# A change to a kernel

A Trainium2 kernel in raw Bass. Each change is traced through the code before it is run; then its result is given, and at the end why.

## The inputs

From the reference program:

~~~python
kernel_name = 'mk_conv_attn_hybrid_d2_conv_nchw128_r4_2dc75a'
~~~

The reference program's inputs, by name, type and shape:

~~~text
x: float32 [4, 32, 16, 16]
L0_conv_W_fc: float32 [32, 32]
L0_conv_b_fc: float32 [32]
L0_conv_gamma: float32 [32]
L0_conv_beta: float32 [32]
L1_ffn_sigma: float32 [16]
L1_ffn_phi: float32 [1024, 16]
L1_ffn_M_u: float32 [4, 3, 32, 32]
L1_ffn_M_phi_plus: float32 [4, 16, 32, 32]
L1_ffn_M_phi_minus: float32 [4, 16, 32, 32]
L1_ffn_log_weights: float32 [4]
L1_ffn_gumbel: float32 [4]
~~~

## The kernel

This version passes the check below.

~~~python
from contextlib import ExitStack
import numpy as np
import concourse.bass as bass
from concourse import mybir
ALU = mybir.AluOpType
ACT = mybir.ActivationFunctionType
F32 = mybir.dt.float32
F16 = mybir.dt.float16
I32 = mybir.dt.int32
AX_X = mybir.AxisListType.X
RMAX = bass.bass_isa.ReduceOp.max
B, C, T = 4, 32, 256
P = B * C
HT = T // 2
NX = 4
K = 16
NTAU = 3
PH = P // C
PA = P // C
NM = T // PH
NS = NM // PA
NG = 4
EG = C // NG
PAD = PH
BN_EPS = 1e-5
GN_EPS = 1e-5
LN_EPS = 1e-5
RADIUS2 = 16.0 ** 2
USCALE = 256.0
PTOP = 16.0
TINY = 1e-15
IDENT, CENTER, SAME_C, REP_K = (n * P for n in range(4))
SIGN = 4 * P
COL32 = SIGN + 2
BMASK = COL32 + B
NCONST = BMASK + B * 6
P_WT, P_BIAS, P_GAMMA, P_BETA, P_SIGMA, P_LOGW, P_GUMBEL = 0, P, P + 1, P + 2, P + 3, P + 4, P + 8
P_EXPERT = P_GUMBEL + NX
P_RANK = P_EXPERT + NX
NSMALL = P_RANK + NX
WARM_START, WARM_BN, WARM_Z, WARM_VAR = 7, 4, 4, 1
def stu_hybrid_kernel(nc, x, consts, small, mfilt, phi, mu, out):
    with ExitStack() as ctx:
        def sb(name, shape, dt=F32):
            return ctx.enter_context(nc.sbuf_tensor(name, shape, dt))
        sems = {}
        def sem(name):
            if name not in sems:
                sems[name] = ctx.enter_context(nc.semaphore("s_" + name))
            return sems[name]
        bank = [ctx.enter_context(nc.psum_tensor(f"bank{i}", [P, 512], F32)) for i in range(4)]
        quad = ctx.enter_context(nc.psum_tensor("quad", [P, 4, 512], F32))
        chainA, chainB, gbank = bank[0], bank[1], (bank[2][:, :], bank[3][:, :])
        x_sb = sb("x_sb", [P, T])
        cst = sb("cst", [P, NCONST])
        ident16 = sb("ident16", [P, P], F16)
        sml = sb("sml", [P, NSMALL])
        m_sb = sb("m_sb", [P, C * C])
        phi_sb = sb("phi_sb", [P, T])
        phis = sb("phis", [P, T])
        mu_sb = sb("mu_sb", [P, NX, C])
        mumix = sb("mumix", [P, NX, C])
        mtap = sb("mtap", [P, C])
        halfblk = sb("halfblk", [P, B, P], F16)
        hq = sb("hq", [P, 2, T], F16)
        busy = sb("busy", [P, 512], F16)
        spare = sb("spare", [P, 8])
        cover = sb("cover", [P, NX])
        mask0 = sb("mask0", [P, T + PH * PA])
        maskp = sb("maskp", [P, T])
        eps = sb("eps", [P, 4])
        lg = sb("lg", [P, 6 * NX])
        tiny = sb("tiny", [P, 32])
        wsum = sb("wsum", [P, 2, NX])
        rw = sb("rw", [P, P])
        amaxp = sb("amaxp", [P, 1])
        amaxm = sb("amaxm", [P, 2])
        rowmax = sb("rowmax", [P, 1])
        mumax = sb("mumax", [P, NX])
        gmaxp = sb("gmaxp", [P, 1])
        gmaxm = sb("gmaxm", [P, 2])
        mst = sb("mst", [P, C, C], F16)
        phst = sb("phst", [P, T], F16)
        gh = sb("gh", [P, NM, C], F16)
        gl = sb("gl", [P, NM, C], F16)
        g0 = sb("g0", [P, C])
        st = sb("st", [P, 8])
        h = sb("h", [P, T])
        blk = sb("blk", [P, B, T])
        hsq = sb("hsq", [P, T])
        thr = sb("thr", [P, 2, B])
        sqj = sb("sqj", [P, 2, T])
        hb = sb("hb", [P, T])
        hgraph = sb("hgraph", [P, B, 2, T])
        deg = sb("deg", [P, 2, B])
        rdeg = sb("rdeg", [P, 2, B])
        rdegb = sb("rdegb", [P, 2, B, C])
        rdegc = sb("rdegc", [P, T])
        xe = sb("xe", [P, 2, P])
        edgec = sb("edgec", [P, T])
        edget = sb("edget", [P, 2, B, C])
        conv = sb("conv", [P, T])
        bnst = sb("bnst", [P, B, 6])
        y = sb("y", [P, T])
        th = sb("th", [P, T])
        silu = sb("silu", [P, T])
        x1 = sb("x1", [P, T])
        wo = sb("wo", [P, T])
        xm = sb("xm", [P, T])
        sq = sb("sq", [P, T])
        std = sb("std", [P, 8])
        rstd = sb("rstd", [P, 8])
        rstdb = sb("rstdb", [P, 2, B, C])
        z = sb("z", [P, T])
        zt = sb("zt", [P, 2, B, C])
        e_sb = sb("e_sb", [P, B, 2, T])
        den = sb("den", [P, 2, B])
        o_sb = sb("o_sb", [P, T])
        t2 = sb("t2", [P, T])
        u32 = sb("u32", [P, T])
        u2 = sb("u2", [P, 2, PAD + T], F16)
        v2 = sb("v2", [P, 2, B, T], F16)
        yb = sb("yb", [P, B, T])
        res = sb("res", [P, T])
        ident = cst[:, IDENT:IDENT + P]
        logits, expl, soft, ranked, wts, onehot = (lg[:, n * NX:(n + 1) * NX] for n in range(6))
        lmax, lsum, smax, ws, sig, sc_m, isc, p2_m, sc_phi, p2_phi, lrec, bnd, fmax = \
            (tiny[:, n:n + 1] for n in range(13))
        mean, var, gstd, grstd = (st[:, n:n + 1] for n in range(4))
        bnaff = sb("bnaff", [P, 10])
        bstd, brstd, ba2, bb2, gamma2, beta2, nmean = (bnaff[:, n + 2:n + 3] for n in range(7))
        rs6 = sb("rs6", [P, 6])
        cs6 = sb("cs6", [P, 6])
        block = ctx.enter_context(nc.Block())
        mixbank = (gbank[0], quad[:, 1, :])
        gacc = (gbank[0], gbank[1], quad[:, 2, :], quad[:, 3, :])
        @block.sync
        def _(sp):
            sp.dma_start(x_sb[:, :], x).then_inc(sem("x_in"), 16)
            sp.dma_start(phi_sb[:, :], phi).then_inc(sem("phi_in"), 16)
            sp.dma_start(m_sb[:, :], mfilt).then_inc(sem("m_in"), 16)
            sp.dma_start(cst[:, :], consts).then_inc(sem("const_in"), 16)
            sp.dma_start(mu_sb[:, :, :], mu.rearrange("p (i f) -> p i f", i=NX)).then_inc(sem("mu_in"), 16)
            sp.wait_ge(sem("res"), 1)
            sp.dma_start(out, res[:, :]).then_inc(sem("out"), 16)
            sp.wait_ge(sem("out"), 16)
        @block.gpsimd
        def _(pool):
            step = [0]
            def link(ins):
                step[0] += 1
                ins.then_inc(sem("pool_step"), 1)
                pool.wait_ge(sem("pool_step"), step[0])
            link(pool.memset(halfblk[:, :, :], 0.0))
            for b in range(B):
                pool.memset(halfblk[32 * b:32 * b + 32, b, :], -0.5).then_inc(sem("halfblk"), 1)
            pool.wait_ge(sem("halfblk"), B)
            pool.memset(blk[:, :, :], 0.0).then_inc(sem("zero"), 1)
            pool.memset(u2[:, :, 0:PAD], 0.0).then_inc(sem("zero"), 1)
            pool.wait_ge(sem("amaxp"), 1)
            pool.wait_ge(sem("zero"), 2)
            pool.partition_all_reduce(gmaxp[:, :], amaxp[:, :], P, RMAX).then_inc(sem("gmaxp"), 1)
            pool.wait_ge(sem("small_in"), 16)
            pool.wait_ge(sem("h"), 1)
            pool.wait_ge(sem("gmaxp"), 1)
            pool.tensor_scalar(hb[:, :], h[:, :], sml[:, P_BIAS:P_BIAS + 1], 0.0, ALU.add, ALU.add)\
                .then_inc(sem("hb"), 1)
            pool.wait_ge(sem("const_in"), 16)
            pool.wait_ge(sem("scale_phi"), 1)
            pool.wait_ge(sem("hb"), 1)
            link(pool.tensor_scalar(phis[:, :], phi_sb[:, :], sc_phi, 0.0, ALU.mult, ALU.add))
            link(pool.tensor_tensor(phis[:, :].rearrange("p (m s) -> p m s", s=2),
                                    phis[:, :].rearrange("p (m s) -> p m s", s=2),
                                    cst[:, SIGN:SIGN + 2].unsqueeze(1).broadcast_to([P, HT, 2]), ALU.mult))
            link(pool.tensor_scalar(phst[:, :], phis[:, :], 1.0, 0.0, ALU.mult, ALU.add))
            for g in (1, 3):
                r = slice(32 * g, 32 * g + 32)
                pool.tensor_tensor(phst[r, :], phis[r, :], phst[r, :], ALU.subtract).then_inc(sem("phst"), 1)
            pool.wait_ge(sem("amaxm"), 2)
            pool.wait_ge(sem("phst"), 2)
            pool.partition_all_reduce(gmaxm[:, :], amaxm[:, :], P, RMAX).then_inc(sem("gmaxm"), 1)
            pool.wait_ge(sem("mu_in"), 16)
            pool.wait_ge(sem("wts"), 1)
            pool.wait_ge(sem("gmaxm"), 1)
            link(pool.tensor_tensor(mumix[:, :, :], mu_sb[:, :, :], wts.unsqueeze(2).broadcast_to([P, NX, C]),
                                    ALU.mult))
            link(pool.tensor_tensor(mumix[:, 0:2, :], mumix[:, 0:2, :], mumix[:, 2:4, :], ALU.add))
            link(pool.tensor_tensor(mtap[:, :], mumix[:, 0, :], mumix[:, 1, :], ALU.add))
            pool.wait_ge(sem("scale_m"), 1)
            link(pool.tensor_scalar(mtap[:, :], mtap[:, :], sc_m, 0.0, ALU.mult, ALU.add))
            link(pool.tensor_scalar(mtap[:, :], mtap[:, :], sc_phi, 0.0, ALU.mult, ALU.add))
            pool.wait_ge(sem("onehot"), 1)
            link(pool.tensor_scalar(cover[:, :], onehot, isc, 0.0, ALU.mult, ALU.add))
            for i in range(1, NX):
                link(pool.tensor_tensor(cover[:, i:i + 1], cover[:, i:i + 1], cover[:, i - 1:i], ALU.add))
            link(pool.memset(mask0[:, :], 0.0))
            for i in range(NX):
                lo = 0 if i == NX - 1 else T >> (i + 1)
                seg = mask0[:, lo:T >> i]
                pool.tensor_scalar(seg, seg, cover[:, i:i + 1], 0.0, ALU.add, ALU.add).then_inc(sem("mask"), 1)
            pool.wait_ge(sem("mask"), NX)
            for a in range(PA):
                r = slice(32 * a, 32 * a + 32)
                pool.tensor_scalar(maskp[r, :], mask0[r, PH * a:PH * a + T], 1.0, 0.0, ALU.mult, ALU.add)\
                    .then_inc(sem("mask"), 1)
            for q in range(NG):
                pool.wait_ge(sem(f"g_low{q}"), 1)
            pool.wait_ge(sem("mask"), NX + PA)
            link(pool.tensor_tensor(g0[:, :], gh[:, 0, :], gl[:, 0, :], ALU.add))
            link(pool.tensor_tensor(g0[:, :], g0[:, :], mtap[:, :], ALU.add))
            link(pool.tensor_scalar(gh[:, 0, :], g0[:, :], 1.0, 0.0, ALU.mult, ALU.add))
            pool.tensor_tensor(gl[:, 0, :], g0[:, :], gh[:, 0, :], ALU.subtract).then_inc(sem("g_ready"), 1)
        @block.scalar
        def _(act):
            act.dma_start(sml[:, :], small).then_inc(sem("small_in"), 16)
            loads = []
            def tables(func):
                loads.append(func)
                act.activation(spare[:, len(loads) - 1:len(loads)], eps[:, 0:1], func)
            def g_high(q):
                act.wait_ge(sem("g_psum"), q + 1)
                act.activation(gh[:, :, EG * q:EG * q + EG].rearrange("p m e -> p e m"),
                               gacc[q].rearrange("p (e m) -> p e m", e=EG), ACT.Copy)\
                   .then_inc(sem(f"g_high{q}"), 1)
            act.wait_ge(sem("eps"), 1)
            tables(ACT.Sqrt)
            act.wait_ge(sem("gn_mv"), 1)
            act.activation(gstd, var, ACT.Sqrt, bias=eps[:, 0:1]).then_inc(sem("gn_std"), 1)
            act.wait_ge(sem("small_in"), 16)
            act.activation(sig, sml[:, P_SIGMA:P_SIGMA + 1], ACT.Sqrt).then_inc(sem("sig"), 1)
            act.wait_ge(sem("sig"), 1)
            act.activation(sig, sig, ACT.Sqrt).then_inc(sem("sig"), 1)
            act.wait_ge(sem("h"), 1)
            act.activation(hq[:, 0, :], h[:, :], ACT.Square).then_inc(sem("hsq_high"), 1)
            act.activation(hsq[:, :], h[:, :], ACT.Square).then_inc(sem("hsq"), 1)
            act.wait_ge(sem("zero"), 1)
            for b in (2, 3):
                r = slice(32 * b, 32 * b + 32)
                act.activation(blk[r, b, :], h[r, :], ACT.Copy).then_inc(sem("blk_a"), 1)
            act.wait_ge(sem("logits"), 1)
            act.activation(expl, ranked, ACT.Exp, accum_out=lsum).then_inc(sem("expl"), 1)
            tables(ACT.Sqrt)
            act.wait_ge(sem("sqj_psum"), 1)
            act.activation(sqj[:, :, :], chainB[:, :].rearrange("p (b t) -> p b t", b=2), ACT.Copy, scale=-1.0)\
               .then_inc(sem("sqj"), 1)
            act.wait_ge(sem("xe_psum"), 1)
            act.activation(xe[:, :, :], gbank[1][:, 0:2 * P].rearrange("p (h f) -> p h f", h=2), ACT.Copy)\
               .then_inc(sem("xe"), 1)
            act.wait_ge(sem("const_in"), 16)
            act.activation(ident16[:, :], ident, ACT.Copy).then_inc(sem("ident16"), 1)
            act.wait_ge(sem("edge_psum"), 1)
            act.activation(edgec[:, :], chainA[:, 0:T], ACT.Copy).then_inc(sem("edgec"), 1)
            act.wait_ge(sem("rdegc_psum"), 1)
            act.activation(rdegc[:, :], chainA[:, 0:T], ACT.Copy).then_inc(sem("rdegc"), 1)
            for n in range(2):
                act.wait_ge(sem("mix_psum"), n + 1)
                act.activation(mst[:, 16 * n:16 * n + 16, :], mixbank[n].rearrange("p (e d) -> p e d", d=C),
                               ACT.Copy).then_inc(sem("mst_high"), 1)
            act.wait_ge(sem("bn_mv"), 1)
            act.activation(bstd, bnaff[:, 1:2], ACT.Sqrt, bias=eps[:, 1:2]).then_inc(sem("bn_std"), 1)
            tables(ACT.Exp)
            act.wait_ge(sem("halves"), 1)
            act.activation(th[:, :], conv[:, :], ACT.Tanh, scale=ba2, bias=bb2).then_inc(sem("th"), 1)
            tables(ACT.Sqrt)
            act.wait_ge(sem("xm_psum"), 1)
            act.activation(sq[:, :], quad[:, 0, 0:T], ACT.Square).then_inc(sem("sq"), 1)
            g_high(0)
            act.wait_ge(sem("var_psum"), 1)
            act.activation(std[:, :], chainA[:, T:T + 2 * B], ACT.Sqrt, bias=eps[:, 2:3]).then_inc(sem("std"), 1)
            tables(ACT.Exp)
            for b in (2, 3):
                act.wait_ge(sem("z"), 1)
                r = slice(32 * b, 32 * b + 32)
                act.activation(blk[r, b, :], z[r, :], ACT.Copy).then_inc(sem("blk_a"), 1)
            g_high(2)
            g_high(3)
            act.wait_ge(sem("zt_psum"), 1)
            act.activation(zt[:, :, :, :].rearrange("p h b c -> p (h b c)"), chainB[:, 0:T], ACT.Copy)\
               .then_inc(sem("zt"), 1)
            for b in range(B):
                act.wait_ge(sem("scores"), b + 1)
                for n in range(2):
                    act.activation(e_sb[:, b, n, :], quad[:, b, n * T:(n + 1) * T], ACT.Exp,
                                   accum_out=den[:, n, b:b + 1]).then_inc(sem("exp"), 1)
            act.wait_ge(sem("av"), 1)
            act.activation(o_sb[:, :], chainA[:, 0:T], ACT.Copy).then_inc(sem("o"), 1)
            tables(ACT.Sqrt)
            act.wait_ge(sem("xm_psum"), 2)
            act.activation(sq[:, :], quad[:, 0, 0:T], ACT.Square).then_inc(sem("sq"), 1)
            act.wait_ge(sem("var_psum"), 2)
            act.activation(std[:, :], chainA[:, T:T + 2 * B], ACT.Sqrt, bias=eps[:, 3:4], scale=USCALE ** -2)\
               .then_inc(sem("std"), 1)
            for bk in range(3):
                act.wait_ge(sem("v_psum"), bk + 1)
                act.activation(v2[:, bk // 2, 2 * (bk % 2):2 * (bk % 2) + 2, :],
                               quad[:, bk, :].rearrange("p (b t) -> p b t", b=2), ACT.Copy).then_inc(sem("v"), 1)
        @block.tensor
        def _(pe):
            def g_psum(n):
                pe.wait_ge(sem("phst"), 2)
                pe.wait_ge(sem("mst_low"), n // 2 + 1)
                for e in range(EG):
                    for q in range(PH):
                        mm = pe.matmul(gacc[n][32 * q:32 * q + 32, NM * e:NM * e + NM],
                                       mst[:, EG * n + e, :], phst[:, q:T:PH], start=True, stop=True)
                mm.then_inc(sem("g_psum"), 1)
            def keep_busy(dst, count):
                for _ in range(count):
                    pe.matmul(dst, busy[:, 0:P], busy[:, :], start=True, stop=True)
            def turn(dst, src, signal):
                for n in range(2):
                    mm = pe.transpose(dst[:, n * P:(n + 1) * P], src[:, n * P:(n + 1) * P], ident)
                mm.then_inc(sem(signal), 1)
            def turn_rows(dst, rows, signal):
                for n in range(2):
                    for b in range(B):
                        mm = pe.matmul(dst[32 * b:32 * b + 32, n * P:(n + 1) * P],
                                       rows[:, n * B + b:n * B + b + 1].broadcast_to([P, C]), ident,
                                       start=True, stop=True)
                mm.then_inc(sem(signal), 1)
            def gram(b, src, signal, nth):
                if nth == 0:
                    pe.wait_ge(sem("blk_v" if b < 2 else "blk_a"), b % 2 + 1)
                elif b == 1:
                    pe.wait_ge(sem("blk_v"), 3)
                else:
                    pe.wait_ge(sem("blk_a"), b + 1)
                    pe.wait_ge(sem(f"g_low{b}"), 1)
                for n in range(2):
                    mm = pe.matmul(quad[:, b, n * T:(n + 1) * T], blk[:, b, n * HT:(n + 1) * HT], src[:, :],
                                   start=True, stop=(nth == 1 or b >= 2))
                    if nth == 0 and b < 2:
                        if b == 0 and n == 0:
                            pe.wait_ge(sem("hsq_high"), 1)
                            pe.wait_ge(sem("hsq_low"), 1)
                            pe.wait_ge(sem("halfblk"), B)
                        for part in range(2):
                            mm = pe.matmul(quad[:, b, n * T:(n + 1) * T], halfblk[:, b, :], hq[:, part, :],
                                           start=False, stop=(part == 1))
                mm.then_inc(sem(signal), 1)
            def mix(n):
                pe.matmul(mixbank[n], rw[:, :], m_sb[:, 512 * n:512 * n + 512], start=True, stop=True)\
                  .then_inc(sem("mix_psum"), 1)
            def edge_sums(b):
                pe.wait_ge(sem("compare"), 2 * b + 2)
                for n in range(2):
                    mm = pe.matmul(chainA[32 * b:32 * b + 32, 0:T], xe[:, n, 32 * b:32 * b + 32], hgraph[:, b, n, :],
                                   start=(n == 0), stop=(n == 1))
                return mm
            pe.wait_ge(sem("busy"), 1)
            keep_busy(gbank[1], WARM_START)
            pe.wait_ge(sem("h"), 1)
            gram(0, h, "gram", 0)
            for n in range(2):
                for part in range(2):
                    mm = pe.matmul(gbank[0][:, n * B:(n + 1) * B], hq[:, part, n * HT:(n + 1) * HT],
                                   halfblk[:, :, 0], start=(part == 0), stop=(part == 1))
            mm.then_inc(sem("sqi_psum"), 1)
            gram(1, h, "gram", 0)
            for b in (2, 3):
                for part in range(2):
                    mm = pe.matmul(chainB[:, (b - 2) * T:(b - 1) * T], halfblk[:, b, :], hq[:, part, :],
                                   start=(part == 0), stop=(part == 1))
            mm.then_inc(sem("sqj_psum"), 1)
            gram(2, h, "gram", 0)
            pe.wait_ge(sem("small_in"), 16)
            for n in range(2):
                mm = pe.matmul(gbank[1][:, n * P:(n + 1) * P], h[:, n * HT:(n + 1) * HT], sml[:, P_WT:P_WT + P],
                               start=True, stop=True)
            mm.then_inc(sem("xe_psum"), 1)
            gram(3, h, "gram", 0)
            pe.wait_ge(sem("xe"), 1)
            for b in range(B):
                mm = edge_sums(b)
            mm.then_inc(sem("edge_psum"), 1)
            pe.wait_ge(sem("const_in"), 16)
            pe.wait_ge(sem("edgec"), 1)
            turn(chainB, edgec, "edget_psum")
            pe.wait_ge(sem("rdeg"), 1)
            turn_rows(chainA, rdeg[:, :, :].rearrange("p h b -> p (h b)"), "rdegc_psum")
            pe.wait_ge(sem("edget"), 1)
            for n in range(2):
                for b in range(B):
                    mm = pe.matmul(quad[32 * b:32 * b + 32, 0, 0:T], edget[:, n, b, :], hgraph[:, b, n, :],
                                   start=(n == 0), stop=(n == 1))
            mm.then_inc(sem("vert_psum"), 1)
            pe.wait_ge(sem("m_in"), 16)
            pe.wait_ge(sem("rw"), 1)
            pe.wait_ge(sem("thr"), 1)
            mix(0)
            mix(1)
            pe.wait_ge(sem("bnst"), 1)
            pe.matmul(chainB[:, 0:B * 6], cst[:, SAME_C:SAME_C + P], bnst[:, :, :].rearrange("p b s -> p (b s)"),
                      start=True, stop=True).then_inc(sem("bn_psum"), 1)
            g_psum(0)
            g_psum(1)
            pe.wait_ge(sem("vert"), 1)
            pe.matmul(quad[:, 0, 0:T], cst[:, CENTER:CENTER + P], x_sb[:, :], start=True, stop=False)
            pe.wait_ge(sem("bn_mv"), 1)
            keep_busy(chainB[:, :], WARM_BN)
            pe.wait_ge(sem("silu"), 1)
            pe.matmul(quad[:, 0, 0:T], cst[:, CENTER:CENTER + P], silu[:, :], start=False, stop=True)\
              .then_inc(sem("xm_psum"), 1)
            g_psum(2)
            def variance(n_th):
                pe.wait_ge(sem("sq"), n_th)
                for n in range(2):
                    mm = pe.matmul(chainA[:, T + n * B:T + (n + 1) * B], sq[:, n * P:(n + 1) * P], cst[:, COL32:COL32 + B],
                                   start=True, stop=True)
                mm.then_inc(sem("var_psum"), 1)
            variance(1)
            g_psum(3)
            pe.wait_ge(sem("rstd"), 1)
            turn_rows(chainA, rstd, "rstdc_psum")
            keep_busy(chainB[:, :], WARM_Z)
            pe.wait_ge(sem("z"), 1)
            for n in range(2):
                mm = pe.matmul(quad[:, 0, n * T:(n + 1) * T], z[0:C, n * HT:(n + 1) * HT], z[0:C, :],
                               start=True, stop=True)
            mm.then_inc(sem("scores"), 1)
            turn(chainB, z, "zt_psum")
            for b in range(1, B):
                gram(b, z, "scores", 1)
            pe.wait_ge(sem("zt"), 1)
            for b in range(B):
                pe.wait_ge(sem("exp"), 2 * b + 2)
                for n in range(2):
                    mm = pe.matmul(chainA[32 * b:32 * b + 32, 0:T], zt[:, n, b, :], e_sb[:, b, n, :],
                                   start=(n == 0), stop=(n == 1))
            mm.then_inc(sem("av"), 1)
            pe.wait_ge(sem("rstd"), 2)
            turn_rows(chainB, rstd, "rden_psum")
            pe.wait_ge(sem("x1"), 1)
            pe.matmul(quad[:, 0, 0:T], cst[:, CENTER:CENTER + P], x1[:, :], start=True, stop=False)
            pe.wait_ge(sem("wo"), 1)
            pe.matmul(quad[:, 0, 0:T], cst[:, CENTER:CENTER + P], wo[:, :], start=False, stop=True)\
              .then_inc(sem("xm_psum"), 1)
            variance(2)
            pe.wait_ge(sem("t2"), 1)
            pe.matmul(chainB[:, 0:T], ident, t2[:, :], start=True, stop=False, skip_group_check=True)
            pe.wait_ge(sem("g_low1"), 1)
            keep_busy(gbank[1], WARM_VAR)
            pe.wait_ge(sem("rstd"), 3)
            turn_rows(chainA, rstd, "rstdc_psum")
            pe.wait_ge(sem("ident16"), 1)
            pe.wait_ge(sem("zero"), 2)
            pe.wait_ge(sem("xm"), 2)
            def to_phases(part, signal):
                pe.wait_ge(sem(signal), 1)
                for b in range(B):
                    for q in range(PH):
                        mm = pe.matmul(quad[32 * q:32 * q + 32, 2 * part + b // 2, (b % 2) * T:(b % 2) * T + T],
                                       ident16[:, 32 * b:32 * b + 32], u2[:, part, PAD - q:PAD - q + T],
                                       start=True, stop=True)
                    if b % 2:
                        mm.then_inc(sem("v_psum"), 1)
            def convolve(pair, g, part, first=False, last=False):
                acc = gbank[pair].rearrange("p (b t) -> p b t", b=2)
                for s in range(NS):
                    lag = PH * PA * s
                    mm = pe.matmul(acc[:, :, lag:T], g[:, PA * s:PA * s + PA, :].rearrange("p a e -> p (a e)"),
                                   v2[:, part, 2 * pair:2 * pair + 2, 0:T - lag],
                                   start=(first and s == 0), stop=(last and s == NS - 1), skip_group_check=True)
                if last:
                    mm.then_inc(sem("stu_psum"), 1)
            to_phases(0, "u_high")
            pe.wait_ge(sem("g_ready"), 1)
            pe.wait_ge(sem("v"), 1)
            convolve(0, gl, 0, first=True)
            to_phases(1, "u_low")
            convolve(0, gh, 0)
            pe.wait_ge(sem("v"), 3)
            convolve(0, gh, 1, last=True)
            convolve(1, gl, 0, first=True)
            convolve(1, gh, 0)
            pe.wait_ge(sem("v_last"), 1)
            convolve(1, gh, 1, last=True)
            for a in range(PA):
                for b in range(B):
                    if a == 0 and b % 2 == 0:
                        pe.wait_ge(sem("stu"), b // 2 + 1)
                    mm = pe.matmul(chainB[32 * b:32 * b + 32, PH * a:T], ident[:, 32 * a:32 * a + 32],
                                   yb[:, b, 0:T - PH * a], start=False, stop=(a == PA - 1), skip_group_check=True)
            mm.then_inc(sem("back"), 1)
        @block.vector
        def _(dve):
            step = [0]
            def link(ins):
                step[0] += 1
                ins.then_inc(sem("dve_step"), 1)
                dve.wait_ge(sem("dve_step"), step[0])
            def mark(ins):
                step[0] += 1
                ins.then_inc(sem("dve_step"), 1)
            def settle():
                dve.wait_ge(sem("dve_step"), step[0])
            def g_low(q):
                dve.wait_ge(sem(f"g_high{q}"), 1)
                dve.tensor_tensor(gl[:, :, EG * q:EG * q + EG].rearrange("p m e -> p e m"),
                                  gacc[q].rearrange("p (e m) -> p e m", e=EG),
                                  gh[:, :, EG * q:EG * q + EG].rearrange("p m e -> p e m"),
                                  ALU.subtract).then_inc(sem(f"g_low{q}"), 1)
            def g_high1():
                dve.wait_ge(sem("g_psum"), 2)
                dve.tensor_copy(gh[:, :, EG:2 * EG].rearrange("p m e -> p e m"),
                                gacc[1].rearrange("p (e m) -> p e m", e=EG)).then_inc(sem("g_high1"), 1)
            def mst_low(n):
                dve.wait_ge(sem("mst_high"), n + 1)
                lower = mst[P // 2:P, 16 * n:16 * n + 16, :].rearrange("p e d -> p (e d)")
                dve.tensor_tensor(lower, mixbank[n][P // 2:P, :], lower, ALU.subtract).then_inc(sem("mst_low"), 1)
            def block_of(b, src):
                r = slice(32 * b, 32 * b + 32)
                dve.tensor_copy(blk[r, b, :], src[r, :]).then_inc(sem("blk_v"), 1)
            for n, v in enumerate((GN_EPS, BN_EPS, LN_EPS, LN_EPS * USCALE ** -2)):
                ins = dve.memset(eps[:, n:n + 1], v)
            ins.then_inc(sem("eps"), 1)
            dve.memset(busy[:, :], 1.0).then_inc(sem("busy"), 1)
            dve.wait_ge(sem("x_in"), 16)
            link(dve.bn_stats(rs6[:, :], x_sb[:, :]))
            dve.bn_aggr(st[:, 0:2], rs6[:, :]).then_inc(sem("gn_mv"), 1)
            dve.wait_ge(sem("phi_in"), 16)
            dve.tensor_reduce(amaxp[:, :], phi_sb[:, :], AX_X, ALU.max, apply_absolute_value=True)\
               .then_inc(sem("amaxp"), 1)
            dve.wait_ge(sem("gn_std"), 1)
            link(dve.reciprocal(grstd, gstd))
            dve.tensor_scalar(h[:, :], x_sb[:, :], mean, grstd, ALU.subtract, ALU.mult).then_inc(sem("h"), 1)
            dve.wait_ge(sem("h"), 1)
            dve.wait_ge(sem("zero"), 1)
            block_of(0, h)
            dve.wait_ge(sem("small_in"), 16)
            mark(dve.tensor_tensor(logits, sml[:, P_LOGW:P_LOGW + NX], sml[:, P_GUMBEL:P_GUMBEL + NX], ALU.add))
            dve.wait_ge(sem("hsq"), 1)
            dve.wait_ge(sem("hsq_high"), 1)
            dve.tensor_tensor(hq[:, 1, :], hsq[:, :], hq[:, 0, :], ALU.subtract).then_inc(sem("hsq_low"), 1)
            settle()
            mark(dve.reduce_max(lmax, logits, AX_X))
            block_of(1, h)
            settle()
            dve.tensor_scalar(ranked, logits, lmax, None, ALU.subtract).then_inc(sem("logits"), 1)
            dve.wait_ge(sem("m_in"), 16)
            mark(dve.tensor_reduce(rowmax[:, :], m_sb[:, :], AX_X, ALU.max, apply_absolute_value=True))
            dve.wait_ge(sem("mu_in"), 16)
            mark(dve.tensor_reduce(mumax[:, :], mu_sb[:, :, :], AX_X, ALU.max, apply_absolute_value=True))
            dve.wait_ge(sem("gmaxp"), 1)
            mark(dve.tensor_scalar(bnd, gmaxp[:, :], TINY, None, ALU.max))
            dve.wait_ge(sem("sqi_psum"), 1)
            dve.tensor_scalar(thr[:, :, :].rearrange("p h b -> p (h b)"), gbank[0][:, 0:2 * B], -1.0, -RADIUS2 / 2,
                              ALU.mult, ALU.add).then_inc(sem("thr"), 1)
            settle()
            mark(dve.tensor_scalar(p2_phi.bitcast(I32), bnd.bitcast(I32), 0x7F800000, None, ALU.bitwise_and))
            def compare(b, n):
                dve.wait_ge(sem("gram"), b + 1)
                if b < 2:
                    ins = dve.tensor_scalar(hgraph[:, b, n, :], quad[:, b, n * T:(n + 1) * T], thr[:, n, b:b + 1],
                                            0.0, ALU.is_gt, ALU.add, accum_out=deg[:, n, b:b + 1])
                else:
                    dve.wait_ge(sem("sqj"), 1)
                    ins = dve.scalar_tensor_tensor(out=hgraph[:, b, n, :], in0=quad[:, b, n * T:(n + 1) * T],
                                                   scalar=thr[:, n, b:b + 1], in1=sqj[:, b - 2, :],
                                                   op0=ALU.subtract, op1=ALU.is_gt, accum_out=deg[:, n, b:b + 1])
                ins.then_inc(sem("compare"), 1)
            dve.wait_ge(sem("thr"), 1)
            compare(0, 0)
            settle()
            mark(dve.reciprocal(sc_phi, p2_phi))
            dve.wait_ge(sem("expl"), 1)
            mark(dve.reciprocal(lrec, lsum))
            compare(0, 1)
            settle()
            dve.tensor_scalar(sc_phi, sc_phi, PTOP / 2, None, ALU.mult).then_inc(sem("scale_phi"), 1)
            mark(dve.tensor_scalar(soft, expl, lrec, None, ALU.mult))
            settle()
            mark(dve.reduce_max(smax, soft, AX_X))
            compare(1, 0)
            settle()
            mark(dve.scalar_tensor_tensor(out=ranked, in0=soft, scalar=smax, in1=sml[:, P_RANK:P_RANK + NX],
                                          op0=ALU.is_equal, op1=ALU.mult))
            compare(1, 1)
            settle()
            mark(dve.reduce_max(fmax, ranked, AX_X))
            compare(2, 0)
            settle()
            dve.tensor_scalar(onehot, ranked, fmax, None, ALU.is_equal).then_inc(sem("onehot"), 1)
            mark(dve.scalar_tensor_tensor(out=wts, in0=ranked, scalar=fmax, in1=soft,
                                          op0=ALU.is_equal, op1=ALU.subtract))
            compare(2, 1)
            settle()
            dve.tensor_tensor(wts, wts, soft, ALU.add).then_inc(sem("wts"), 1)
            compare(3, 0)
            dve.wait_ge(sem("wts"), 1)
            dve.wait_ge(sem("sig"), 2)
            settle()
            mark(dve.scalar_tensor_tensor(out=wsum[:, 0, :], in0=wts, scalar=sig, in1=sml[:, P_EXPERT:P_EXPERT + NX],
                                          op0=ALU.mult, op1=ALU.mult, accum_out=ws))
            dve.scalar_tensor_tensor(out=wsum[:, 1, :], in0=wts, scalar=1.0, in1=mumax[:, :],
                                     op0=ALU.mult, op1=ALU.mult, accum_out=amaxm[:, 1:2]).then_inc(sem("amaxm"), 1)
            compare(3, 1)
            settle()
            dve.tensor_tensor(amaxm[:, 0:1], rowmax[:, :], ws, ALU.mult).then_inc(sem("amaxm"), 1)
            dve.wait_ge(sem("compare"), 2 * B)
            dve.reciprocal(rdeg[:, :, :], deg[:, :, :]).then_inc(sem("rdeg"), 1)
            dve.wait_ge(sem("gmaxm"), 1)
            link(dve.tensor_tensor(bnd, gmaxm[:, 1:2], sc_phi, ALU.mult))
            link(dve.scalar_tensor_tensor(out=bnd, in0=bnd, scalar=1.0 / (16.0 * PTOP), in1=gmaxm[:, 0:1],
                                          op0=ALU.mult, op1=ALU.max))
            link(dve.tensor_scalar(bnd, bnd, TINY, None, ALU.max))
            link(dve.tensor_scalar(p2_m.bitcast(I32), bnd.bitcast(I32), 0x7F800000, None, ALU.bitwise_and))
            mark(dve.reciprocal(sc_m, p2_m))
            dve.wait_ge(sem("rdeg"), 1)
            dve.wait_ge(sem("edget_psum"), 1)
            dve.tensor_tensor(edget[:, :, :, :], chainB[:, 0:T].rearrange("p (h b c) -> p h b c", h=2, b=B),
                              rdeg[:, :, :].unsqueeze(3).broadcast_to([P, 2, B, C]), ALU.mult)\
               .then_inc(sem("edget"), 1)
            settle()
            mark(dve.tensor_scalar(sc_m, sc_m, PTOP / 2, None, ALU.mult))
            mark(dve.tensor_tensor(isc, p2_m, p2_phi, ALU.mult))
            settle()
            mark(dve.tensor_tensor(ws, ws, sc_m, ALU.mult))
            dve.tensor_scalar(isc, isc, 4.0 / PTOP ** 2 / USCALE, None, ALU.mult).then_inc(sem("scale_m"), 1)
            settle()
            dve.wait_ge(sem("const_in"), 16)
            dve.tensor_scalar(rw[:, :], cst[:, REP_K:REP_K + P], ws, None, ALU.mult).then_inc(sem("rw"), 1)
            dve.wait_ge(sem("vert_psum"), 1)
            dve.wait_ge(sem("rdegc"), 1)
            dve.tensor_tensor(conv[:, :], quad[:, 0, 0:T], rdegc[:, :], ALU.mult).then_inc(sem("vert"), 1)
            dve.wait_ge(sem("vert"), 1)
            dve.wait_ge(sem("hb"), 1)
            link(dve.tensor_tensor(conv[:, :], conv[:, :], hb[:, :], ALU.add))
            link(dve.bn_stats(cs6[:, :], conv[:, :]))
            dve.tensor_tensor(bnst[:, :, :], cst[:, BMASK:BMASK + B * 6].rearrange("p (b s) -> p b s", b=B),
                              cs6[:, :].unsqueeze(1).broadcast_to([P, B, 6]), ALU.mult).then_inc(sem("bnst"), 1)
            dve.wait_ge(sem("bn_psum"), 1)
            dve.bn_aggr(bnaff[:, 0:2], chainB[:, 0:B * 6]).then_inc(sem("bn_mv"), 1)
            mst_low(0)
            mark(dve.tensor_scalar(gamma2, sml[:, P_GAMMA:P_GAMMA + 1], 0.5, None, ALU.mult))
            mark(dve.tensor_scalar(beta2, sml[:, P_BETA:P_BETA + 1], 0.5, None, ALU.mult))
            dve.wait_ge(sem("bn_mv"), 1)
            mark(dve.tensor_scalar(nmean, bnaff[:, 0:1], -1.0, None, ALU.mult))
            dve.wait_ge(sem("bn_std"), 1)
            link(dve.reciprocal(brstd, bstd))
            link(dve.tensor_tensor(ba2, brstd, gamma2, ALU.mult))
            dve.scalar_tensor_tensor(out=bb2, in0=ba2, scalar=nmean, in1=beta2, op0=ALU.mult, op1=ALU.add)\
               .then_inc(sem("halves"), 1)
            dve.wait_ge(sem("halves"), 1)
            dve.tensor_scalar(y[:, :], conv[:, :], ba2, bb2, ALU.mult, ALU.add).then_inc(sem("y"), 1)
            mst_low(1)
            dve.wait_ge(sem("y"), 1)
            dve.wait_ge(sem("th"), 1)
            dve.scalar_tensor_tensor(out=silu[:, :], in0=th[:, :], scalar=1.0, in1=y[:, :],
                                     op0=ALU.add, op1=ALU.mult).then_inc(sem("silu"), 1)
            dve.wait_ge(sem("silu"), 1)
            dve.tensor_tensor(x1[:, :], silu[:, :], x_sb[:, :], ALU.add).then_inc(sem("x1"), 1)
            g_high1()
            dve.wait_ge(sem("sq"), 1)
            dve.tensor_copy(xm[:, :], quad[:, 0, 0:T]).then_inc(sem("xm"), 1)
            g_low(1)
            dve.wait_ge(sem("std"), 1)
            dve.reciprocal(rstd[:, :], std[:, :]).then_inc(sem("rstd"), 1)
            g_low(0)
            dve.wait_ge(sem("xm"), 1)
            dve.wait_ge(sem("rstdc_psum"), 1)
            dve.tensor_tensor(z[:, :], xm[:, :], chainA[:, 0:T], ALU.mult).then_inc(sem("z"), 1)
            dve.wait_ge(sem("z"), 1)
            block_of(1, z)
            g_low(2)
            g_low(3)
            dve.wait_ge(sem("exp"), 2 * B)
            dve.reciprocal(rstd[:, :], den[:, :, :].rearrange("p h b -> p (h b)")).then_inc(sem("rstd"), 1)
            dve.wait_ge(sem("o"), 1)
            dve.wait_ge(sem("rden_psum"), 1)
            dve.tensor_tensor(wo[:, :], chainB[:, 0:T], o_sb[:, :], ALU.mult).then_inc(sem("wo"), 1)
            dve.wait_ge(sem("wo"), 1)
            dve.tensor_tensor(t2[:, :], wo[:, :], x1[:, :], ALU.add).then_inc(sem("t2"), 1)
            dve.wait_ge(sem("sq"), 2)
            dve.tensor_copy(xm[:, :], quad[:, 0, 0:T]).then_inc(sem("xm"), 1)
            dve.wait_ge(sem("std"), 2)
            dve.reciprocal(rstd[:, :], std[:, :]).then_inc(sem("rstd"), 1)
            dve.wait_ge(sem("xm"), 2)
            dve.wait_ge(sem("rstdc_psum"), 2)
            uh, ul = (u2[:, n, PAD:PAD + T] for n in range(2))
            dve.tensor_tensor(uh, xm[:, :], chainA[:, 0:T], ALU.mult).then_inc(sem("u_high"), 1)
            link(dve.tensor_tensor(u32[:, :], xm[:, :], chainA[:, 0:T], ALU.mult))
            dve.tensor_tensor(ul, u32[:, :], uh, ALU.subtract).then_inc(sem("u_low"), 1)
            dve.wait_ge(sem("v_psum"), 4)
            dve.tensor_copy(v2[:, 1, 2:4, :], quad[:, 3, :].rearrange("p (b t) -> p b t", b=2))\
               .then_inc(sem("v_last"), 1)
            dve.wait_ge(sem("mask"), NX + PA)
            for pair in range(2):
                dve.wait_ge(sem("stu_psum"), pair + 1)
                dve.tensor_tensor(yb[:, 2 * pair:2 * pair + 2, :], gbank[pair].rearrange("p (b t) -> p b t", b=2),
                                  maskp[:, :].unsqueeze(1).broadcast_to([P, 2, T]), ALU.mult).then_inc(sem("stu"), 1)
            dve.wait_ge(sem("back"), 1)
            dve.tensor_copy(res[:, :], chainB[:, 0:T]).then_inc(sem("res"), 1)
def constants():
    p = np.arange(P)
    group, chan = p // C, p % C
    same_group = group[:, None] == group[None, :]
    same_chan = chan[:, None] == chan[None, :]
    k = p % K
    minus = (p // K) % 2
    c = np.zeros((P, NCONST))
    c[:, IDENT:IDENT + P] = np.eye(P)
    c[:, CENTER:CENTER + P] = (same_chan - 1.0 / C) * same_group
    c[:, SAME_C:SAME_C + P] = same_chan
    c[:, REP_K:REP_K + P] = (k[:, None] == k[None, :]) & (minus[:, None] == minus[None, :])
    c[:, SIGN] = 1.0
    c[:, SIGN + 1] = 1.0 - 2.0 * minus
    c[:, COL32:COL32 + B] = (group[:, None] == np.arange(B)) / C
    c[:, BMASK:BMASK + B * 6] = np.repeat(group[:, None] == np.arange(B), 6, axis=1)
    return c.astype(np.float32)
def kernel(x, L0_conv_W_fc, L0_conv_b_fc, L0_conv_gamma, L0_conv_beta, L1_ffn_sigma, L1_ffn_phi, L1_ffn_M_u,
           L1_ffn_M_phi_plus, L1_ffn_M_phi_minus, L1_ffn_log_weights, L1_ffn_gumbel):
    import concourse.bacc as bacc
    from concourse.bass_utils import run_bass_kernel_spmd
    as_np = np.asarray
    small = np.zeros((P, NSMALL), np.float32)
    for b in range(B):
        small[32 * b:32 * b + 32, P_WT + 32 * b:P_WT + 32 * b + 32] = as_np(L0_conv_W_fc).T
    small[:, P_BIAS] = np.tile(as_np(L0_conv_b_fc), B)
    small[:, P_GAMMA] = np.tile(as_np(L0_conv_gamma), B)
    small[:, P_BETA] = np.tile(as_np(L0_conv_beta), B)
    small[:, P_SIGMA] = np.tile(as_np(L1_ffn_sigma), P // K)
    small[:, P_LOGW:P_LOGW + NX] = as_np(L1_ffn_log_weights)
    small[:, P_GUMBEL:P_GUMBEL + NX] = as_np(L1_ffn_gumbel)
    small[:, P_EXPERT:P_EXPERT + NX] = np.repeat(np.eye(NX), P // NX, axis=0)
    small[:, P_RANK:P_RANK + NX] = np.arange(NX, 0, -1)
    mfilt = np.stack([as_np(L1_ffn_M_phi_plus), as_np(L1_ffn_M_phi_minus)], 1).transpose(0, 1, 2, 4, 3).reshape(P, C * C)
    phi4 = np.tile(as_np(L1_ffn_phi)[:T].T, (P // K, 1))
    mu = as_np(L1_ffn_M_u)
    mu4 = np.zeros((PH, C, NX, C), np.float32)
    mu4[:NTAU] = mu.transpose(1, 2, 0, 3)
    ins = {
        "in_x": np.ascontiguousarray(as_np(x)).reshape(P, T),
        "in_consts": constants(),
        "in_small": small,
        "in_mfilt": np.ascontiguousarray(mfilt),
        "in_phi": np.ascontiguousarray(phi4),
        "in_mu": mu4.reshape(P, NX * C),
    }
    nc = bacc.Bacc("TRN2", target_bir_lowering=False, num_devices=1)
    aps = [nc.dram_tensor(n, a.shape, mybir.dt.from_np(a.dtype), kind="ExternalInput").ap() for n, a in ins.items()]
    out = nc.dram_tensor("out", (P, T), F32, kind="ExternalOutput").ap()
    stu_hybrid_kernel(nc, *aps, out)
    r = run_bass_kernel_spmd(nc, [ins], core_ids=[0])
    return r.results[0]["out"].reshape(B, C, 16, 16)
~~~

## The check

Each version is built for the chip and then run in the instruction-level simulator with its race detector on. The run must end, and the outputs must be finite and agree with the reference within bounds. A version can fail by a data race, a semaphore race, a deadlock, NaN or inf, wrong values, a read of memory that it has not written, or a refusal by the build. The simulator fills memory that was never written with NaN and refuses most reads of bytes that still belong to an earlier tile.

## Change 1, to the kernel above

~~~diff
--- before.py
+++ after.py
@@ -114,7 +114,7 @@
         z = sb("z", [P, T])
         zt = sb("zt", [P, 2, B, C])
         e_sb = sb("e_sb", [P, B, 2, T])
-        den = sb("den", [P, 2, B])
+        den = sb("den", [P, 2])
         o_sb = sb("o_sb", [P, T])
         t2 = sb("t2", [P, T])
         u32 = sb("u32", [P, T])
@@ -268,10 +268,6 @@
             act.wait_ge(sem("var_psum"), 1)
             act.activation(std[:, :], chainA[:, T:T + 2 * B], ACT.Sqrt, bias=eps[:, 2:3]).then_inc(sem("std"), 1)
             tables(ACT.Exp)
-            for b in (2, 3):
-                act.wait_ge(sem("z"), 1)
-                r = slice(32 * b, 32 * b + 32)
-                act.activation(blk[r, b, :], z[r, :], ACT.Copy).then_inc(sem("blk_a"), 1)
             g_high(2)
             g_high(3)
             act.wait_ge(sem("zt_psum"), 1)
@@ -279,9 +275,13 @@
                .then_inc(sem("zt"), 1)
             for b in range(B):
                 act.wait_ge(sem("scores"), b + 1)
-                for n in range(2):
-                    act.activation(e_sb[:, b, n, :], quad[:, b, n * T:(n + 1) * T], ACT.Exp,
-                                   accum_out=den[:, n, b:b + 1]).then_inc(sem("exp"), 1)
+                if b < B - 1:
+                    act.activation(e_sb[:, b, :, :].rearrange("p h t -> p (h t)"), quad[:, b, :], ACT.Exp)\
+                       .then_inc(sem("exp"), 2)
+                else:
+                    for n in range(2):
+                        act.activation(e_sb[:, b, n, :], quad[:, b, n * T:(n + 1) * T], ACT.Exp,
+                                       accum_out=den[:, n:n + 1]).then_inc(sem("exp"), 1)
             act.wait_ge(sem("av"), 1)
             act.activation(o_sb[:, :], chainA[:, 0:T], ACT.Copy).then_inc(sem("o"), 1)
             tables(ACT.Sqrt)
@@ -338,6 +338,14 @@
                             mm = pe.matmul(quad[:, b, n * T:(n + 1) * T], halfblk[:, b, :], hq[:, part, :],
                                            start=False, stop=(part == 1))
                 mm.then_inc(sem(signal), 1)
+            def scores(first):
+                for n in range(2):
+                    for b in (first, first + 1):
+                        r = slice(32 * b, 32 * b + 32)
+                        mm = pe.matmul(quad[:, b, n * T:(n + 1) * T], z[r, n * HT:(n + 1) * HT], z[r, :],
+                                       start=True, stop=True)
+                        if n:
+                            mm.then_inc(sem("scores"), 1)
             def mix(n):
                 pe.matmul(mixbank[n], rw[:, :], m_sb[:, 512 * n:512 * n + 512], start=True, stop=True)\
                   .then_inc(sem("mix_psum"), 1)
@@ -414,21 +422,26 @@
             turn_rows(chainA, rstd, "rstdc_psum")
             keep_busy(chainB[:, :], WARM_Z)
             pe.wait_ge(sem("z"), 1)
-            for n in range(2):
-                mm = pe.matmul(quad[:, 0, n * T:(n + 1) * T], z[0:C, n * HT:(n + 1) * HT], z[0:C, :],
-                               start=True, stop=True)
-            mm.then_inc(sem("scores"), 1)
+            scores(0)
             turn(chainB, z, "zt_psum")
-            for b in range(1, B):
-                gram(b, z, "scores", 1)
+            pe.wait_ge(sem("g_low2"), 1)
+            pe.wait_ge(sem("g_low3"), 1)
+            scores(2)
             pe.wait_ge(sem("zt"), 1)
             for b in range(B):
                 pe.wait_ge(sem("exp"), 2 * b + 2)
                 for n in range(2):
                     mm = pe.matmul(chainA[32 * b:32 * b + 32, 0:T], zt[:, n, b, :], e_sb[:, b, n, :],
                                    start=(n == 0), stop=(n == 1))
+                if b < B - 1:
+                    for m in range(2):
+                        for n in range(2):
+                            dd = pe.matmul(chainB[:, m * B + b:m * B + b + 1],
+                                           e_sb[:, b, n, m * HT:(m + 1) * HT], cst[:, SIGN:SIGN + 1],
+                                           start=(n == 0), stop=(n == 1))
+                    dd.then_inc(sem("den"), 1)
             mm.then_inc(sem("av"), 1)
-            pe.wait_ge(sem("rstd"), 2)
+            pe.wait_ge(sem("rden"), 2)
             turn_rows(chainB, rstd, "rden_psum")
             pe.wait_ge(sem("x1"), 1)
             pe.matmul(quad[:, 0, 0:T], cst[:, CENTER:CENTER + P], x1[:, :], start=True, stop=False)
@@ -440,7 +453,7 @@
             pe.matmul(chainB[:, 0:T], ident, t2[:, :], start=True, stop=False, skip_group_check=True)
             pe.wait_ge(sem("g_low1"), 1)
             keep_busy(gbank[1], WARM_VAR)
-            pe.wait_ge(sem("rstd"), 3)
+            pe.wait_ge(sem("rstd"), 2)
             turn_rows(chainA, rstd, "rstdc_psum")
             pe.wait_ge(sem("ident16"), 1)
             pe.wait_ge(sem("zero"), 2)
@@ -518,9 +531,6 @@
             dve.wait_ge(sem("x_in"), 16)
             link(dve.bn_stats(rs6[:, :], x_sb[:, :]))
             dve.bn_aggr(st[:, 0:2], rs6[:, :]).then_inc(sem("gn_mv"), 1)
-            dve.wait_ge(sem("phi_in"), 16)
-            dve.tensor_reduce(amaxp[:, :], phi_sb[:, :], AX_X, ALU.max, apply_absolute_value=True)\
-               .then_inc(sem("amaxp"), 1)
             dve.wait_ge(sem("gn_std"), 1)
             link(dve.reciprocal(grstd, gstd))
             dve.tensor_scalar(h[:, :], x_sb[:, :], mean, grstd, ALU.subtract, ALU.mult).then_inc(sem("h"), 1)
@@ -537,6 +547,9 @@
             block_of(1, h)
             settle()
             dve.tensor_scalar(ranked, logits, lmax, None, ALU.subtract).then_inc(sem("logits"), 1)
+            dve.wait_ge(sem("phi_in"), 16)
+            dve.tensor_reduce(amaxp[:, :], phi_sb[:, :], AX_X, ALU.max, apply_absolute_value=True)\
+               .then_inc(sem("amaxp"), 1)
             dve.wait_ge(sem("m_in"), 16)
             mark(dve.tensor_reduce(rowmax[:, :], m_sb[:, :], AX_X, ALU.max, apply_absolute_value=True))
             dve.wait_ge(sem("mu_in"), 16)
@@ -629,11 +642,12 @@
             link(dve.bn_stats(cs6[:, :], conv[:, :]))
             dve.tensor_tensor(bnst[:, :, :], cst[:, BMASK:BMASK + B * 6].rearrange("p (b s) -> p b s", b=B),
                               cs6[:, :].unsqueeze(1).broadcast_to([P, B, 6]), ALU.mult).then_inc(sem("bnst"), 1)
+            mst_low(0)
             dve.wait_ge(sem("bn_psum"), 1)
             dve.bn_aggr(bnaff[:, 0:2], chainB[:, 0:B * 6]).then_inc(sem("bn_mv"), 1)
-            mst_low(0)
             mark(dve.tensor_scalar(gamma2, sml[:, P_GAMMA:P_GAMMA + 1], 0.5, None, ALU.mult))
             mark(dve.tensor_scalar(beta2, sml[:, P_BETA:P_BETA + 1], 0.5, None, ALU.mult))
+            mst_low(1)
             dve.wait_ge(sem("bn_mv"), 1)
             mark(dve.tensor_scalar(nmean, bnaff[:, 0:1], -1.0, None, ALU.mult))
             dve.wait_ge(sem("bn_std"), 1)
@@ -643,7 +657,6 @@
                .then_inc(sem("halves"), 1)
             dve.wait_ge(sem("halves"), 1)
             dve.tensor_scalar(y[:, :], conv[:, :], ba2, bb2, ALU.mult, ALU.add).then_inc(sem("y"), 1)
-            mst_low(1)
             dve.wait_ge(sem("y"), 1)
             dve.wait_ge(sem("th"), 1)
             dve.scalar_tensor_tensor(out=silu[:, :], in0=th[:, :], scalar=1.0, in1=y[:, :],
@@ -660,12 +673,15 @@
             dve.wait_ge(sem("xm"), 1)
             dve.wait_ge(sem("rstdc_psum"), 1)
             dve.tensor_tensor(z[:, :], xm[:, :], chainA[:, 0:T], ALU.mult).then_inc(sem("z"), 1)
-            dve.wait_ge(sem("z"), 1)
-            block_of(1, z)
             g_low(2)
             g_low(3)
+            rs3 = rstd[:, :].rearrange("p (h b) -> p h b", b=B)
+            dve.wait_ge(sem("rstdc_psum"), 1)
+            dve.wait_ge(sem("den"), B - 1)
+            dve.reciprocal(rs3[:, :, 0:B - 1], chainB[:, 0:2 * B].rearrange("p (h b) -> p h b", b=B)[:, :, 0:B - 1])\
+               .then_inc(sem("rden"), 1)
             dve.wait_ge(sem("exp"), 2 * B)
-            dve.reciprocal(rstd[:, :], den[:, :, :].rearrange("p h b -> p (h b)")).then_inc(sem("rstd"), 1)
+            dve.reciprocal(rs3[:, :, B - 1:B], den[:, :].unsqueeze(2)).then_inc(sem("rden"), 1)
             dve.wait_ge(sem("o"), 1)
             dve.wait_ge(sem("rden_psum"), 1)
             dve.tensor_tensor(wo[:, :], chainB[:, 0:T], o_sb[:, :], ALU.mult).then_inc(sem("wo"), 1)
~~~

### Trace

1. Hunks in order.
- `den` shrinks from [P,2,B] to [P,2].
- ACT loses the two `blk` copies of `z`, with their `z` waits and `blk_a` increments 3 and 4.
- ACT's exp becomes one 512-wide activation for b = 0..2 with `then_inc(sem("exp"), 2)`. For b = 3 it stays two halves with `accum_out=den[:, n:n + 1]`.
- PE gains `scores(first)`, which replaces the `gram(.., 1)` calls. It also gains waits on `g_low2` and `g_low3`, the column-sum matmuls into `chainB`, semaphores `den` and `rden`, and the final `rstd` wait drops from 3 to 2.
- DVE moves the `amaxp` reduce after `logits`, moves `mst_low(0)` and `mst_low(1)` earlier, drops `block_of(1, z)`, and writes the denominators' reciprocals in two pieces.

2. `den` shape. Its users are the b = 3 activations (`den[:, n:n + 1]`, n = 0, 1) and `den[:, :].unsqueeze(2)`, of shape [P,2,1]. The target `rs3[:, :, B - 1:B]` is [P,2,1] as well. Both columns are written before `exp` reaches 8, which DVE awaits. No unwritten column is read.

3. Removed `blk` copies. Waits on `blk_a` ≥ 3, 4 and `blk_v` ≥ 3 stand only in `gram` with nth = 1, which is no longer called. The nth = 0 calls wait at most for 2 on each, and both are still supplied by the copies of `h`. No waiter is orphaned.

4. Exp counts. PE waits `2 * b + 2`: 2 after b = 0, 4 after b = 1, 6 after b = 2, and 8 after both halves of b = 3. DVE waits 8, and the total is 2+2+2+1+1 = 8. Only ACT increments. The Trainium skill's overview speaks of compute semaphores stepping by 1. Could the step of 2 be refused? The DMA page describes larger completion steps only for DMA, so the skill does not settle this for an engine instruction. The call takes the amount as an argument. This stays a small build risk. In shape, `quad[:, b, :]` is 512 fp32, one bank, and `e_sb[:, b, :, :]` flattened is 512 contiguous elements.

5. `scores(0)`. Issue order is (n0,b0), (n0,b1), (n1,b0)+1, (n1,b1)+1. ACT's wait for 1 covers both b = 0 halves, because "the Trainium skill", page TensorE: Matmul & The Clock Gate, has matmuls complete in program order. The wait for 2 covers b = 1. Operands are `z[r, ...]` with K = 32, starting at partitions 0 and 32, later 64 and 96; the same page lists all four as legal row tiles. lhsT and rhs share the start.

6. Could different row tiles meet in one bank? That raises a collision under the PSUM rules. Row tile 0 writes quad bank 0, tile 32 bank 1, tile 64 bank 2 and tile 96 bank 3. Each bank has one tile. After (n1,b1), `turn(chainB, z, ...)` uses another bank, and the next full-row write into quad bank 0 comes after `rden` ≥ 2, hence after ACT has read it.

7. Previous readers of those banks. Bank 0 held the centred values, read by ACT's `sq` and DVE's `xm` copy. DVE waits `sq`, then waits `xm` before computing `z`, and PE waits `z`. Bank 1 is `mixbank[1]`, read by ACT's second `mst_high` and then `mst_low(1)`. PE passed `mst_low` ≥ 2 in `g_psum(2)`. Banks 2 and 3 are `gacc[2]` and `gacc[3]`, and PE waits `g_low2` and `g_low3`; each `g_low` itself waits its `g_high`. All readers are ahead of the new writes.

8. Cycle check around `scores(2)`. DVE reaches `g_low(2)` right after `z`, with no PE dependency besides `g_psum` 3 and 4, already issued by PE. ACT does `g_high(2)`, `g_high(3)` before waiting for `zt_psum`. No one waits on `scores` first, so the chain moves.

9. Column sums, values. For b = 0, m = 1, `out[i]` = sum over n and p of `e_sb[p,0,n,128+i]`, that is, the sum over rows of exp(S[row, 128+i]). The old value was the row sum of row 128+i. S = zᵀz is symmetric, so the two agree to fp32 rounding. The rhs is `cst[:, SIGN:SIGN + 1]`, set by `c[:, SIGN] = 1.0`, and `const_in` was awaited earlier by PE. Result column m*B+b matches the `(h b)` order of `rs3` and `turn_rows`.

10. Column sums, PSUM bits. In `chainB`, each column does n = 0 start, n = 1 stop before the next start. A later start clears bits over the bank, but finished sums keep their data. The `chainA` groups between lie in another bank. Columns 3 and 7 are not refreshed, and the read is `[:, :, 0:B - 1]`, so they are skipped.

11. `chainB` neighbours. ACT read `zt` out of it, and PE waits `zt` before the first sum. DVE reads it only after `den` ≥ 3, the last sum. PE's next write is `turn_rows(chainB, ...)` after `rden` ≥ 2, so DVE's read is over. The b = 3 matmuls in between go to `chainA`. `mm` after the loop is the b = 3, n = 1 product, since the sums use `dd`, so `av` marks the right instruction.

12. `rstd` reuse. The first content was read by the first `rstdc_psum` turn, and DVE waits that before overwriting. The two pieces are disjoint. The last `std` reciprocal comes after `rden_psum`, whose turn read the denominators. Increments of `rstd` are now exactly two, matching waits 1 and 2. `den` gets 3, `rden` gets 2.

13. Dropped DVE wait on `z`. The next DVE work does not read `z`. The next overwrite of `xm` follows `den` ≥ 3, which follows PE's wait on `z`, so the old read is ordered. PE's `chainA` products also follow that wait, so the read of `chainA` by `z` is safe.

14. `amaxp` move. Pool stalls at `amaxp` after issuing both `zero` memsets, and DVE needs only `halfblk` and `zero` results, or `h` products, before the reduce. No loop. `phi_sb` is read by Pool only after `scale_phi`, which follows `phi_in`. DVE's own `gmaxp` wait still comes later.

15. `mst_low` moves. `mst_low(0)` needs `mst_high` 1, from `mix(0)`, which PE issues before waiting `bnst`. ACT makes both `mst_high` before its `bn_mv` wait, so `mst_low(1)` before DVE's own `bn_mv` wait is reachable too. Meanwhile the PE batch-norm product writes `chainB`, away from `mixbank`. `g_psum(0)` overwrites `gbank[0]` only after `mst_low` 1. The `link` on `brstd` waits the full step count, covering `gamma2`, `beta2` and `nmean`.

16. Weighing. No fault was followed to its end. The riskiest new access is the DVE read of `chainB[:, 0:2 * B]` between PE writes, closed by `dve.wait_ge(sem("den"), B - 1)` and `pe.wait_ge(sem("rden"), 2)`. Remaining doubt rests on build acceptance of the step of 2 and of the row tile at partition 96. The forecast is a pass.

Verdict before the run: it passes the check (chance of passing: 84 in 100).

### Result

The version passed the check.

## Why change 1 passed

A near version failed with a data race:

~~~text
PsumBankConflict: PSUM bank conflict (core 0): DVE READ(bank0) and the earlier PE WRITE(bank0) both use PSUM bank 0, partitions 96-127, and nothing orders them: the earlier instruction is PE instruction #240 and engine DVE is only synchronized with PE instructions through #238.
Prior Instruction I-498 :  PE Matmult out=[dt.float32@bank0_set+49152:[[512, 32], [1, 256]]] in=[dt.float32@e_sb_set+1792:[[2048, 128], [1, 256]], dt.float32@zt_set+224:[[256, 128], [1, 32]]] start_tensor_calc=False stop_tensor_calc=True tile_size=(128, 32) tile_position=(0, 96)  update:S[s_av]++1
[cut]
~~~

From that version to this one:

~~~diff
--- before.py
+++ after.py
@@ -437,5 +437,5 @@
                     for m in range(2):
                         for n in range(2):
-                            dd = pe.matmul(chainA[:, T + m * B + b:T + m * B + b + 1],
+                            dd = pe.matmul(chainB[:, m * B + b:m * B + b + 1],
                                            e_sb[:, b, n, m * HT:(m + 1) * HT], cst[:, SIGN:SIGN + 1],
                                            start=(n == 0), stop=(n == 1))
@@ -679,5 +679,5 @@
             dve.wait_ge(sem("rstdc_psum"), 1)
             dve.wait_ge(sem("den"), B - 1)
-            dve.reciprocal(rs3[:, :, 0:B - 1], chainA[:, T:T + 2 * B].rearrange("p (h b) -> p h b", b=B)[:, :, 0:B - 1])\
+            dve.reciprocal(rs3[:, :, 0:B - 1], chainB[:, 0:2 * B].rearrange("p (h b) -> p h b", b=B)[:, :, 0:B - 1])\
                .then_inc(sem("rden"), 1)
             dve.wait_ge(sem("exp"), 2 * B)
~~~

The place most likely to break is DVE's early reciprocal of the first three denominators, because PE is still at work when it runs. `dve.wait_ge(sem("den"), B - 1)` orders DVE only behind the column sums of b = 0 to 2. PE may then go on to the b = 3 products, which write `chainA[32 * b:32 * b + 32, 0:T]`, partitions 96-127.

In the near version the sums lay in `chainA[:, T + m * B + b:...]` and DVE read `chainA[:, T:T + 2 * B]`. The columns are disjoint, but the bank and quadrant are those of the b = 3 write. The message names that write: PE #240, `tile_position=(0, 96)`, updating `s_av`, with DVE synchronized only through #238. The DVE instruction is cut; it is likely this reciprocal.

The rule stands in the message and in the Trainium skill's page "PSUM — Partial Sum Buffer": two engines must be ordered by bank and quadrant, not by address.

Here the sums and the read are in `chainB`. After the third `den` increment PE next writes `chainB` in `turn_rows(chainB, rstd, "rden_psum")`, behind `pe.wait_ge(sem("rden"), 2)`. Before the sums, `pe.wait_ge(sem("zt"), 1)` clears ACT's read of that bank.

The trace in hindsight. The forecast was right. Step 11 decided it: the last sum precedes DVE's read, the b = 3 products go to `chainA`, and `rden` holds back PE's next write to `chainB`. Step 14 is false in "DVE needs only `halfblk` and `zero` results": DVE has no wait on `halfblk`, and from Pool it needs only `zero` ≥ 1 before the reduce. Its conclusion of no loop stands. The pass settles two doubts of steps 4 and 16 for this build and simulator: `then_inc(sem("exp"), 2)` on an ACT instruction and the row tile at partition 96 are accepted. A chip was not run. Step 4's doubt rested on builder behaviour that is not printed.

To carry over. When a result is read early from PSUM while PE continues past the awaited increment, list PE's later writes by bank and quadrant up to PE's next wait that only passes after the read (here `rden` ≥ 2), even where their columns are disjoint from the read.
